# Expert loop: second-layer weight and bias reloads move from the SP queue to the ACT queue, and first-layer prefetch on SP gets a new gate

A Trainium2 kernel in raw Bass, reviewed for correctness before it was run.

## The reference

~~~python
import numpy as np
import jax
import jax.numpy as jnp
def _softmax(x, axis=-1):
    return jax.nn.softmax(x, axis=axis)
def _gelu(x):
    return jax.nn.gelu(x, approximate=True)
def _silu(x):
    return jax.nn.silu(x)
def _sigmoid(x):
    return jax.nn.sigmoid(x)
def _layernorm(x, axis=-1, eps=1e-05):
    m = jnp.mean(x, axis=axis, keepdims=True)
    v = jnp.var(x, axis=axis, keepdims=True)
    return (x - m) / jnp.sqrt(v + eps)
def _scatter_add(tgt, idx, src, axis=0):
    return tgt.at[idx].add(src)
def _segment_sum(src, seg, n):
    return jax.ops.segment_sum(src, seg, n)
kernel_name = 'mk_perceiver_d1_seqx_r2_53ed5f'
def setup_inputs(seed: int=0):
    np.random.seed(seed)
    _w = jnp.asarray
    def _rec_inputs():
        import jax
        import jax.numpy as jnp
        _rk = jax.random.key(seed)
        x = 7.22e-05 + 1 * jax.random.normal(jax.random.fold_in(_rk, 1), (8, 64, 512), jnp.float32)
        _lenS = 64 - jax.random.randint(jax.random.fold_in(_rk, 7), (8,), 0, max(1, 64 // 4) + 1, jnp.int32)
        _lenS2 = 1601 - jax.random.randint(jax.random.fold_in(_rk, 8), (8,), 0, max(1, 1601 // 4) + 1, jnp.int32)
        _ctx_1024P = jax.random.normal(jax.random.fold_in(_rk, 11), (8, 16, 512), jnp.float32)
        _ctx_1024c = jax.random.dirichlet(jax.random.fold_in(_rk, 511), 0.3 * jnp.ones((16,), jnp.float32), (8, 1601))
        _ctx_1024t = jnp.einsum('bsk,bkd->bsd', _ctx_1024c, _ctx_1024P)
        _ctx_1024t = _ctx_1024t * jax.lax.rsqrt(jnp.mean(jnp.square(_ctx_1024t)) + 1e-12) * 0.953939
        ctx_1024 = 4.13588e-05 + 0.999923 * (_ctx_1024t + 0.3 * jax.random.normal(jax.random.fold_in(_rk, 611), (8, 1601, 512), jnp.float32))
        return (x, ctx_1024)
    x, ctx_1024 = _rec_inputs()
    def _L0_xattn_setup():
        import jax, jax.numpy as jnp
        import numpy as np
        D_MODEL = 512
        NHEAD = 16
        key = jax.random.key(seed)
        ks = jax.random.split(key, 11)
        B, S, D = (4, 1024, D_MODEL)
        scale = 1.0 / np.sqrt(D)
        inp = {'q': jax.random.normal(ks[0], (B, S, D), jnp.float32), 'k': jax.random.normal(ks[1], (B, S, D), jnp.float32), 'v': jax.random.normal(ks[2], (B, S, D), jnp.float32), 'Wq': jax.random.normal(ks[3], (D, D), jnp.float32) * scale, 'bq': jnp.zeros((D,), jnp.float32), 'Wk': jax.random.normal(ks[4], (D, D), jnp.float32) * scale, 'bk': jnp.zeros((D,), jnp.float32), 'Wv': jax.random.normal(ks[5], (D, D), jnp.float32) * scale, 'bv': jnp.zeros((D,), jnp.float32), 'Wo': jax.random.normal(ks[6], (D, D), jnp.float32) * scale, 'bo': jnp.zeros((D,), jnp.float32)}
        return inp
    _L0_xattn_all = _L0_xattn_setup()
    _L0_xattn_in = {k: v for k, v in _L0_xattn_all.items() if k in ('Wq', 'bq', 'Wk', 'bk', 'Wv', 'bv', 'Wo', 'bo')}
    del _L0_xattn_all
    def _L0_attn_setup():
        import jax, jax.numpy as jnp
        import numpy as np
        B, N, D, H = (4, 1024, 512, 8)
        HD = D // H
        TEMPER = 1.0
        LN_EPS = 1e-05
        def _leaky(x):
            return jnp.where(x > 0, x, 0.01 * x)
        key = jax.random.key(seed)
        ks = jax.random.split(key, 6)
        return {'h': jax.random.normal(ks[0], (B, N, D), dtype=jnp.float32), 'Wl': jax.random.normal(ks[1], (D, D), dtype=jnp.float32) * D ** (-0.5), 'Wr': jax.random.normal(ks[2], (D, D), dtype=jnp.float32) * D ** (-0.5), 'att_l': jax.random.normal(ks[3], (1, HD), dtype=jnp.float32) * HD ** (-0.5), 'att_r': jax.random.normal(ks[4], (1, HD), dtype=jnp.float32) * HD ** (-0.5), 'Wf': jax.random.normal(ks[5], (D, D), dtype=jnp.float32) * D ** (-0.5), 'ln_gamma': jnp.ones((D,), dtype=jnp.float32), 'ln_beta': jnp.zeros((D,), dtype=jnp.float32)}
    _L0_attn_all = _L0_attn_setup()
    _L0_attn_in = {k: v for k, v in _L0_attn_all.items() if k in ('Wl', 'Wr', 'att_l', 'att_r', 'Wf', 'ln_gamma', 'ln_beta')}
    del _L0_attn_all
    def _L0_ffn_setup():
        import jax, jax.numpy as jnp
        import numpy as np
        DIM = 512
        HIDDEN = 2048
        N_EXPERTS = 8
        K = 2
        TEMP = 1.0
        def _expert_ffn(xf, wa, ba, wb, bb):
            h = xf @ wa.T + ba
            h1, h2 = jnp.split(h, 2, axis=-1)
            h = jax.nn.silu(h1) * h2
            return h @ wb.T + bb
        key = jax.random.key(seed)
        ks = jax.random.split(key, 7)
        s = 0.02
        x = jax.random.normal(ks[0], (4, 1024, DIM), dtype=jnp.float32)
        router_w = jax.random.normal(ks[1], (N_EXPERTS, DIM), dtype=jnp.float32) * s
        router_b = jnp.zeros((N_EXPERTS,), dtype=jnp.float32)
        w1 = jax.random.normal(ks[2], (N_EXPERTS, 2 * HIDDEN, DIM), dtype=jnp.float32) * s
        b1 = jnp.zeros((N_EXPERTS, 2 * HIDDEN), dtype=jnp.float32)
        w2 = jax.random.normal(ks[3], (N_EXPERTS, DIM, HIDDEN), dtype=jnp.float32) * s
        b2 = jnp.zeros((N_EXPERTS, DIM), dtype=jnp.float32)
        return {'x': x, 'router_w': router_w, 'router_b': router_b, 'w1': w1, 'b1': b1, 'w2': w2, 'b2': b2}
    _L0_ffn_all = _L0_ffn_setup()
    _L0_ffn_in = {k: v for k, v in _L0_ffn_all.items() if k in ('router_w', 'router_b', 'w1', 'b1', 'w2', 'b2')}
    del _L0_ffn_all
    return {'x': x, 'ctx_1024': ctx_1024, 'L0_xattn_Wq': _L0_xattn_in['Wq'], 'L0_xattn_bq': _L0_xattn_in['bq'], 'L0_xattn_Wk': _L0_xattn_in['Wk'], 'L0_xattn_bk': _L0_xattn_in['bk'], 'L0_xattn_Wv': _L0_xattn_in['Wv'], 'L0_xattn_bv': _L0_xattn_in['bv'], 'L0_xattn_Wo': _L0_xattn_in['Wo'], 'L0_xattn_bo': _L0_xattn_in['bo'], 'L0_attn_Wl': _L0_attn_in['Wl'], 'L0_attn_Wr': _L0_attn_in['Wr'], 'L0_attn_att_l': _L0_attn_in['att_l'], 'L0_attn_att_r': _L0_attn_in['att_r'], 'L0_attn_Wf': _L0_attn_in['Wf'], 'L0_attn_ln_gamma': _L0_attn_in['ln_gamma'], 'L0_attn_ln_beta': _L0_attn_in['ln_beta'], 'L0_ffn_router_w': _L0_ffn_in['router_w'], 'L0_ffn_router_b': _L0_ffn_in['router_b'], 'L0_ffn_w1': _L0_ffn_in['w1'], 'L0_ffn_b1': _L0_ffn_in['b1'], 'L0_ffn_w2': _L0_ffn_in['w2'], 'L0_ffn_b2': _L0_ffn_in['b2']}
def reference(x, ctx_1024, L0_xattn_Wq, L0_xattn_bq, L0_xattn_Wk, L0_xattn_bk, L0_xattn_Wv, L0_xattn_bv, L0_xattn_Wo, L0_xattn_bo, L0_attn_Wl, L0_attn_Wr, L0_attn_att_l, L0_attn_att_r, L0_attn_Wf, L0_attn_ln_gamma, L0_attn_ln_beta, L0_ffn_router_w, L0_ffn_router_b, L0_ffn_w1, L0_ffn_b1, L0_ffn_w2, L0_ffn_b2):
    import jax
    import jax.numpy as jnp
    def _L0_xattn_ref(q, k, v, Wq, bq, Wk, bk, Wv, bv, Wo, bo):
        import jax, jax.numpy as jnp
        import numpy as np
        D_MODEL = 512
        NHEAD = 16
        qp = jnp.einsum('bsd,ed->bse', q, Wq) + bq
        kp = jnp.einsum('bsd,ed->bse', k, Wk) + bk
        vp = jnp.einsum('bsd,ed->bse', v, Wv) + bv
        scale = 1.0 / np.sqrt(D_MODEL / NHEAD)
        scores = jnp.einsum('bqd,bkd->bqk', qp, kp) * scale
        attn = jax.nn.softmax(scores, axis=-1)
        out = jnp.einsum('bqk,bkd->bqd', attn, vp)
        return jnp.einsum('bsd,ed->bse', out, Wo) + bo
    def _L0_attn_ref(h, Wl, Wr, att_l, att_r, Wf, ln_gamma, ln_beta):
        import jax, jax.numpy as jnp
        import numpy as np
        B, N, D, H = (4, 1024, 512, 8)
        HD = D // H
        TEMPER = 1.0
        LN_EPS = 1e-05
        def _leaky(x):
            return jnp.where(x > 0, x, 0.01 * x)
        b, n, d = h.shape
        fl = (h @ Wl.T).reshape(b, n, H, HD).transpose(0, 2, 1, 3)
        fr = (h @ Wr.T).reshape(b, n, H, HD).transpose(0, 2, 1, 3)
        sl = jnp.einsum('bhnd,d->bhn', _leaky(fl), att_l[0])
        sr = jnp.einsum('bhnd,d->bhn', _leaky(fr), att_r[0])
        score = (sl[:, :, :, None] + sr[:, :, None, :]) / TEMPER
        p = jax.nn.softmax(score, axis=-1)
        ctx = jnp.einsum('bhnm,bhmd->bhnd', p, fr)
        h_sa = ctx.transpose(0, 2, 1, 3).reshape(b, n, d)
        fh = h_sa @ Wf.T
        y = h + fh
        mu = jnp.mean(y, axis=-1, keepdims=True)
        var = jnp.mean(jnp.square(y - mu), axis=-1, keepdims=True)
        return (y - mu) * jax.lax.rsqrt(var + LN_EPS) * ln_gamma + ln_beta
    def _L0_ffn_ref(x, router_w, router_b, w1, b1, w2, b2):
        import jax, jax.numpy as jnp
        import numpy as np
        DIM = 512
        HIDDEN = 2048
        N_EXPERTS = 8
        K = 2
        TEMP = 1.0
        def _expert_ffn(xf, wa, ba, wb, bb):
            h = xf @ wa.T + ba
            h1, h2 = jnp.split(h, 2, axis=-1)
            h = jax.nn.silu(h1) * h2
            return h @ wb.T + bb
        b, t, d = x.shape
        logits = (x @ router_w.T + router_b) / TEMP
        topk_val, topk_idx = jax.lax.top_k(logits, K)
        weights = jax.nn.softmax(topk_val, axis=-1)
        xf = x.reshape(-1, d)
        outs = jax.vmap(_expert_ffn, in_axes=(None, 0, 0, 0, 0))(xf, w1, b1, w2, b2)
        outs = jnp.transpose(outs, (1, 0, 2))
        idx = topk_idx.reshape(-1, K)
        gathered = jnp.take_along_axis(outs, idx[:, :, None], axis=1)
        combined = (gathered * weights.reshape(-1, K, 1)).sum(axis=1)
        return combined.reshape(b, t, d)
    x = x + _L0_xattn_ref(_layernorm(x, axis=-1), ctx_1024, ctx_1024, L0_xattn_Wq, L0_xattn_bq, L0_xattn_Wk, L0_xattn_bk, L0_xattn_Wv, L0_xattn_bv, L0_xattn_Wo, L0_xattn_bo)
    x = x + _L0_attn_ref(_layernorm(x, axis=-1), L0_attn_Wl, L0_attn_Wr, L0_attn_att_l, L0_attn_att_r, L0_attn_Wf, L0_attn_ln_gamma, L0_attn_ln_beta)
    x = x + _L0_ffn_ref(_layernorm(x, axis=-1), L0_ffn_router_w, L0_ffn_router_b, L0_ffn_w1, L0_ffn_b1, L0_ffn_w2, L0_ffn_b2)
    return x
_drawn_inputs = setup_inputs
def setup_inputs(seed=0):
    import zlib
    import numpy as np
    out = dict(_drawn_inputs(seed))
    spreads = {'L0_xattn_bq': (0.0, 0.1),
     'L0_xattn_bk': (0.0, 0.8),
     'L0_xattn_bv': (0.0, 0.1),
     'L0_xattn_bo': (0.0, 0.1),
     'L0_attn_ln_gamma': (1.0, 0.2),
     'L0_attn_ln_beta': (0.0, 0.1),
     'L0_ffn_router_b': (0.0, 0.541),
     'L0_ffn_b1': (0.0, 0.8),
     'L0_ffn_b2': (0.0, 0.1)}
    factors = {'L0_attn_Wl': 8.0, 'L0_attn_att_l': 8.0}
    for name, (base, spread) in spreads.items():
        noise = np.random.default_rng([zlib.crc32(name.encode()), seed]).standard_normal(out[name].shape)
        drawn = base * np.exp(spread * noise) if base else spread * noise
        out[name] = jnp.asarray(drawn.astype(out[name].dtype))
    for name, factor in factors.items():
        out[name] = (out[name] * factor).astype(out[name].dtype)
    return out
~~~

## The kernel before

This version passed the check below.

Parts that the change does not touch are left out, as marked.

~~~python
import concourse.bass as bass
from concourse import mybir
from contextlib import ExitStack
F32 = mybir.dt.float32
I32 = mybir.dt.int32
U32 = mybir.dt.uint32
ALU = mybir.AluOpType
ACT = mybir.ActivationFunctionType
AX = mybir.AxisListType
P = 128
B, S, D = 8, 64, 512
KEYS = 1601
TOK = B * S
T = TOK // P
KD = D // P
JF = KEYS // P
REST = KEYS - JF * P
J = JF + 1
H, HD = 8, 64
E, FF = 8, 2048
M2 = FF // P
W = 64
CH_MAX = 2 * TOK // W + E
PAIRS = B // 2
NC = (KEYS + 511) // 512
NCOLS = [min(512, KEYS - n * 512) for n in range(NC)]
PIECES = 4
SCALE = 1.0 / float(D / 16) ** 0.5
EPS = 1e-5
LOWEST = -3.0e38
class Order:
    def __init__(self, eng, sem, base=0):
        self.eng, self.sem, self.base, self.n = eng, sem, base, 0
    def step(self, ins):
        self.n += 1
        ins.then_inc(self.sem, 1)
        return self.n
    def settle(self, n=None):
        self.eng.wait_ge(self.sem, self.base + (self.n if n is None else n))
    def link(self, ins):
        self.step(ins)
        self.settle()
def perceiver_layer(nc, x, ctx_in, ctxT_in_, wq, bq, wk, bk, wv, bv, wo, bo, wl, wr, att_l, att_r, wf, gamma, beta,
                    rw, rb, w1, b1, w2, b2, out):
    es = ExitStack()
    def sem(name):
        return es.enter_context(nc.semaphore(name))
    with es:
        NW1 = M2 * 2 * KD * P
        NW2 = M2 * D
        NARENA = 53170
        arena = es.enter_context(nc.sbuf_tensor("arena", [P, NARENA], F32))
        psum = es.enter_context(nc.psum_tensor("psum", [P, 8 * 512], F32))
        bank = [psum[:, i * 512:(i + 1) * 512] for i in range(8)]
        base_i = es.enter_context(nc.sbuf_tensor("base_i", [P, 2, E + 1], I32))
        dest_i = es.enter_context(nc.sbuf_tensor("dest_i", [P, 2, T], I32))
        rows_in = nc.dram_tensor("rows_in", [(CH_MAX + 2) * W, D], F32, kind="Internal").ap()
        rows_out = nc.dram_tensor("rows_out", [(CH_MAX + 2) * W, D], F32, kind="Internal").ap()
        def area(start, *shape):
# ... lines 60 to 64 left out
            if len(shape) == 1:
                return v
            names = "abcd"[:len(shape)]
            return v.rearrange(f"p ({' '.join(names)}) -> p {' '.join(names)}",
                               **dict(zip(names[1:], shape[1:])))
        W1A, W2A, W1B = 0, NW1, NW1 + NW2
        w1buf = [area(W1A, PIECES, 2, KD, 512), area(W1B, PIECES, 2, KD, 512)]
        w2buf = area(W2A, M2, D)
        NT = 2 * KD * KEYS
        NCTX = J * D
# ... lines 75 to 77 left out
        def take(*shape):
# ... lines 79 to 82 left out
            at += n
            return area(at - n, *shape)
        wv_s, wo_s, wl_s, wr_s, wf_s = (take(KD, D) for _ in range(5))
        wq_s, wk_s, xnT = wl_s, wr_s, wf_s
# ... lines 87 to 134 left out
        at = shared
        b1_s = [take(PIECES, 512) for _ in range(2)]
        cols = take(D)
        b2_s = [cols[0:W, :], take(D)[0:W, :]]
        yrow = cols[W:P, :]
        xg = take(D)[0:W, :]
        xgT = take(KD, W)
        glu = [xn[:, 2, :], take(512)]
        hid = [xn[:, 3, :], take(512)]
        hidT = xn[:, 0:2, :].rearrange("p u (c n) -> p u c n", c=4)
        endD = at
        assert max(endB, endC, endD) <= NARENA, (endB, endC, endD)
        got = area(W1A, 2, T, D)
        x_in = [sem(f"x_in{t}") for t in range(T)]
        wqk_in = sem("wqk_in")
        small_in = sem("small_in")
        wide_in, gb_in = sem("bo_in"), sem("gamma_beta_in")
        ctxT_in = [sem(f"ctxT_in{n}") for n in range(NC)]
        ctx_in_s = sem("ctx_in")
        wc_in = sem("wc_in")
        const_ok = sem("const_ok")
        p_order, v_order, a_order = sem("p_order"), sem("v_order"), sem("a_order")
        var_ok = [sem(f"var{n}_ok") for n in range(4)]
        rstd_ok = [sem(f"rstd{n}_ok") for n in range(4)]
        xn_ok, xb_ok = sem("xn_ok"), sem("xb_ok")
        xt_done, xnT_ok = sem("xt_done"), sem("xnT_ok")
        q_done, qT_ok = sem("q_done"), sem("qT_ok")
        qk_done, qkT_ok = sem("qk_done"), sem("qkT_ok")
        bkq_done, bkq_ok = sem("bkq_done"), sem("bkq_ok")
        qp_ok, sc_done, row_order, nb_ok, exp_ok = sem("qp_ok"), sem("sc_done"), sem("row_order"), sem("nb_ok"), sem("exp_ok")
        prt_done, prT_ok = sem("prt_done"), sem("prT_ok")
        av_done, rec_ok, ao_ok, at_done, aT_ok = sem("av_done"), sem("rec_ok"), sem("ao_ok"), sem("at_done"), sem("aT_ok")
        wvo_in, bv_ok, bvo_done, bo_ok = sem("wvo_in"), sem("bv_ok"), sem("bvo_done"), sem("bo_ok")
        wvo_done, wvo_ok, x1b_ok = sem("wvo_done"), sem("wvo_ok"), sem("x1b_ok")
        o_done, x1_ok = sem("o_done"), sem("x1_ok")
        h_ok, ht_done, hT_ok = sem("h_ok"), sem("ht_done"), sem("hT_ok")
        fl_done, fr_done, fr_ok = sem("fl_done"), sem("fr_done"), sem("fr_ok")
        side_order, sr_ok, srT_done, mxl_ok, srm_done = sem("side_order"), sem("sr_ok"), sem("srT_done"), sem("mxl_ok"), sem("srm_done")
        spread_ok, st_done, arg_ok, pexp_ok = sem("spread_ok"), sem("st_done"), sem("arg_ok"), sem("pexp_ok")
        pden_done, pn_ok, hs_done, hsT_ok = sem("pden_done"), sem("pn_ok"), sem("hs_done"), sem("hsT_ok")
        wf_done = sem("wf_done")
        n_order, y_free = sem("n_order"), sem("y_free")
        xn2_ok, x2t_done, xT_ok = sem("xn2_ok"), sem("x2t_done"), sem("xT_ok")
        lg_done, top_ok, ew_ok, hot_ok, rank_done = sem("lg_done"), sem("top_ok"), sem("ew_ok"), sem("hot_ok"), sem("rank_done")
        base_ok, dest_ok, gate_ok = sem("base_ok"), sem("dest_ok"), sem("gate_ok")
        zero_ok, filled = sem("zero_ok"), sem("filled")
        scattered = sem("scattered")
        w1_in = [[sem(f"w1_in{i}_{n}") for n in range(PIECES)] for i in range(2)]
        w2_in = [sem(f"w2_in{n}") for n in range(2)]
        bias_in = [sem(f"bias_in{i}") for i in range(2)]
        xg_in, xgt_done, xgT_ok = sem("xg_in"), sem("xgt_done"), sem("xgT_ok")
        up_done, lin_ok, silu_ok, hid_ok = sem("up_done"), sem("lin_ok"), sem("silu_ok"), sem("hid_ok")
        hidt_done, hidT_ok, down_done = sem("hidt_done"), sem("hidT_ok"), sem("down_done")
        sum_order, yrow_ok, y_stored = sem("sum_order"), sem("yrow_ok"), sem("y_stored")
        got_in = [sem(f"got_in{t}") for t in range(T)]
        res_ok, stored = sem("res_ok"), sem("stored")
        passed = {e.engine: sem(f"passed_{n}") for n, e in (("pe", nc.tensor), ("pool", nc.gpsimd), ("dve", nc.vector))}
        block = es.enter_context(nc.Block())
        def hold(eng, sem_, value):
            eng.wait_ge(sem_, value)
            eng.sem_inc(passed[eng.engine], 1)
        def chunk_range(eng, e):
            lo = eng.value_load(base_i[0:1, 0, bass.ds(e, 1)], min_val=0, max_val=CH_MAX - 1)
            hi = eng.value_load(base_i[0:1, 0, bass.ds(e + 1, 1)], min_val=1, max_val=CH_MAX)
            return lo, hi
        @block.sync
        def _(sp):
            for t in range(T):
                sp.dma_start(xres[:, t, :], x[t * P:(t + 1) * P, :]).then_inc(x_in[t], 16)
            sp.dma_start(wq_s, wq).then_inc(wqk_in, 16)
            sp.dma_start(wk_s, wk).then_inc(wqk_in, 16)
            def load_turned(i, n):
                o_ = n * 2 * KD * 512
                w_ = 2 * KD * NCOLS[n]
                sp.dma_start(ctxT[n].rearrange("p a k c -> p (a k c)"),
                             ctxT_in_[bass.ds(i, 1), :, o_:o_ + w_].rearrange("o p c -> (o p) c")).then_inc(ctxT_in[n], 16)
            def load_rows(i):
                for a_ in range(2):
                    rows = ctx_in[bass.ds(i * 2 + a_, 1), :, :].rearrange("o k d -> (o k) d")
                    sp.dma_start(ctx[a_][:, 0:JF, :],
                                 rows[0:JF * P, :].rearrange("(p j) d -> p j d", j=JF)).then_inc(ctx_in_s, 16)
                    sp.dma_start(ctx[a_][0:REST, JF, :], rows[JF * P:KEYS, :]).then_inc(ctx_in_s, 16)
            for n in range(NC):
                load_turned(0, n)
            sp.dma_start(wv_s, wv).then_inc(wvo_in, 16)
            sp.dma_start(wo_s, wo).then_inc(wvo_in, 16)
            load_rows(0)
            sp.wait_ge(bkq_done, 1)
            for src, dst in ((wl, wl_s), (wr, wr_s), (wf, wf_s)):
                sp.dma_start(dst, src).then_inc(wc_in, 16)
            with sp.Fori(1, PAIRS) as i:
                for n in range(NC):
                    sp.wait_ge(sc_done, i * NC + (n + 1 - NC))
                    load_turned(i, n)
                sp.wait_ge(av_done, i)
                load_rows(i)
            def load_biases(e, r):
                for a_ in range(2):
                    sp.dma_start(b1_s[r][a_ * W:(a_ + 1) * W, :, :].rearrange("p q c -> p (q c)"),
                                 b1[bass.ds(e, 1), a_, :].rearrange("o c -> (o c)").partition_broadcast(W)).then_inc(bias_in[r], 16)
                sp.dma_start(b2_s[r], b2[bass.ds(e, 1), :].rearrange("o c -> (o c)").partition_broadcast(W)).then_inc(bias_in[r], 16)
            def load_weights(e, r, pieces, last=None):
                for n in pieces:
                    if last is not None:
                        sp.wait_ge(up_done, last * PIECES + (n + 1))
                    sp.dma_start(w1buf[r][:, n, :, :, :].rearrange("p a k c -> p (a k c)"),
                                 w1[bass.ds(e, 1), :, n * (NW1 // PIECES):(n + 1) * (NW1 // PIECES)].rearrange("o p c -> (o p) c"))\
                      .then_inc(w1_in[r][n], 16)
            def load_down(e):
                for n in range(2):
                    sp.dma_start(w2buf[:, n * (M2 // 2):(n + 1) * (M2 // 2), :].rearrange("p m d -> p (m d)"),
                                 w2[bass.ds(e, 1), :, n * (NW2 // 2):(n + 1) * (NW2 // 2)].rearrange("o p c -> (o p) c"))\
                      .then_inc(w2_in[n], 16)
            sp.wait_ge(const_ok, 1)
            wide_zeros = zeros.unsqueeze(1).to_broadcast([P, (CH_MAX + 2) * W * D // (P * P), P])
            for table in (rows_in, rows_out):
                sp.dma_start(table.rearrange("(p m) (k c) -> p (m k) c", p=P, c=P), wide_zeros).then_inc(filled, 16)
            sp.wait_ge(av_done, PAIRS)
            load_weights(0, 0, range(PIECES))
            load_down(0)
            sp.wait_ge(o_done, T)
            load_weights(1, 1, [0])
            sp.wait_ge(fr_done, T)
            load_weights(1, 1, [1])
            sp.wait_ge(wf_done, T)
            load_weights(1, 1, [2])
            sp.wait_ge(lg_done, T)
            sp.wait_ge(filled, 32)
            sp.wait_ge(xg_in, 16)
            load_weights(1, 1, [3])
            sp.wait_ge(base_ok, 1)
            with sp.Fori(0, E // 2 - 1) as ep:
                for r in range(2):
                    _, hi = chunk_range(sp, ep * 2 + r)
                    last = sp.value_load(base_i[0:1, 1, bass.ds(ep * 2 + (r + 1), 1)], min_val=0, max_val=CH_MAX - 1)
                    load_weights(ep * 2 + (r + 2), r, range(0, 2), last)
                    sp.wait_ge(down_done, hi)
                    load_down(ep * 2 + (r + 1))
                    sp.wait_ge(yrow_ok, hi)
                    load_biases(ep * 2 + (r + 2), r)
                    load_weights(ep * 2 + (r + 2), r, range(2, PIECES), last)
            _, hi = chunk_range(sp, E - 2)
            sp.wait_ge(down_done, hi)
            load_down(E - 1)
            for t in range(T):
                sp.wait_ge(res_ok, 2 * (t + 1))
                sp.dma_start(out[t * P:(t + 1) * P, :], xres[:, t, :]).then_inc(stored, 16)
            sp.wait_ge(stored, 16 * T)
        @block.gpsimd
        def _(pool):
            g = nc.gpsimd
            o = Order(pool, p_order)
            o.link(g.memset(ident, 0.0))
            o.link(g.memset(ones, 1.0))
            o.link(g.memset(same, 0.0))
            o.link(g.memset(below, 1.0))
            o.link(g.memset(place, 0.0))
            o.link(g.memset(half, -0.5))
            o.link(g.memset(tri.rearrange("p a b -> p (a b)"), 0.0))
            for e in range(E):
                o.link(g.memset(iota[:, e:e + 1], float(e)))
            for n in range(7):
                o.link(g.memset(over[:, n:n + 1], float(W * (n + 1))))
            o.settle()
            o.link(g.affine_select(out=ident, in_=ident, compare_op=ALU.not_equal, fill=1.0, base=0,
                                   pattern=[[-1, P]], channel_multiplier=1))
            o.link(g.affine_select(out=below, in_=below, compare_op=ALU.is_ge, fill=0.0, base=-1,
                                   pattern=[[1, P]], channel_multiplier=-1))
            o.link(g.affine_select(out=place, in_=place, compare_op=ALU.not_equal, fill=1.0, base=0,
                                   pattern=[[-1, S]], channel_multiplier=1))
            o.link(g.affine_select(out=place, in_=place, compare_op=ALU.not_equal, fill=1.0, base=-S,
                                   pattern=[[-1, S]], channel_multiplier=1))
            for i in range(2):
                o.link(g.memset(same[i * S:(i + 1) * S, i * S:(i + 1) * S], 1.0))
            for e in range(1, E + 1):
                o.link(g.memset(tri[:, e, 0:e], 1.0))
            g.memset(zeros, 0.0).then_inc(const_ok, 1)
            def layer_rstd(kind, n, col):
                pool.wait_ge(var_ok[kind], n + 1)
                g.tensor_tensor(rstd[:, col:col + 1], mv[:, col, 1:2], half, ALU.pow).then_inc(rstd_ok[kind], 1)
            for n in range(T):
                layer_rstd(0, n, n)
            pool.wait_ge(small_in, 16 * 7)
            g.tensor_copy(bv_w, bv_s.unsqueeze(2).to_broadcast([P, KD, P])).then_inc(bv_ok, 1)
            def queries(i):
                g.tensor_copy(qp, qkT[:, :, bass.ds(i * P, P)]).then_inc(qp_ok, 1)
            def tile_rows(ap, t):
                return ap[:, bass.ds(t, 1), :].rearrange("p o d -> p (o d)")
            def tile_c(t, more):
                layer_rstd(1, t, 1)
                if more:
                    pool.wait_ge(sc_done, t * NC + 2 * NC)
                    queries(t + 2)
                pool.wait_ge(h_ok, t + 1)
                rows = tile_rows(xres, t)
                g.tensor_tensor(rows, rows, beta_s, ALU.add).then_inc(x1b_ok, 1)
                layer_rstd(2, t, 2)
                layer_rstd(3, t, 3)
            pool.wait_ge(qkT_ok, KD)
            queries(0)
            pool.wait_ge(sc_done, NC)
            queries(1)
            pool.wait_ge(bo_ok, 1)
            pool.wait_ge(xn_ok, T)
            for t in range(T):
                g.tensor_tensor(xres[:, t, :], xres[:, t, :], bo_s, ALU.add).then_inc(xb_ok, 1)
            pool.wait_ge(gb_in, 32)
            with pool.Fori(0, PAIRS - 2) as t:
                tile_c(t, True)
            tile_c(PAIRS - 2, False)
# ... lines 345 to 348 left out
            for k in range(2):
                for t in range(T):
                    pool.indirect_dma_start(
                        out=rows_in, out_offset=bass.IndirectOffsetOnAxis(ap=dest_i[:, k, t:t + 1].bitcast(U32), axis=0),
                        in_=xn[:, t, :], in_offset=None).then_inc(scattered, 16)
            pool.wait_ge(gate_ok, 1)
# ... lines 355 to 357 left out
            pool.wait_ge(zero_ok, 1)
            pool.dma_start(rows_out[(CH_MAX + 1) * W:(CH_MAX + 2) * W, :], yrow).then_inc(y_stored, 16)
            pool.wait_ge(base_ok, 1)
            total = pool.value_load(base_i[0:1, 0, E:E + 1], min_val=1, max_val=CH_MAX)
            with pool.Fori(0, total) as c:
                pool.wait_ge(xgt_done, c + 1)
                pool.dma_start(xg, rows_in[bass.ds(c * W + W, W), :]).then_inc(xg_in, 16)
                pool.wait_ge(yrow_ok, c + 1)
                pool.dma_start(rows_out[bass.ds(c * W, W), :], yrow).then_inc(y_stored, 16)
            hold(pool, y_stored, (total + 1) * 16)
            for t in range(T):
                for k in range(2):
                    pool.indirect_dma_start(
                        out=got[:, k, t, :], out_offset=None, in_=rows_out,
                        in_offset=bass.IndirectOffsetOnAxis(ap=dest_i[:, k, t:t + 1].bitcast(U32), axis=0)).then_inc(got_in[t], 16)
        @block.scalar
        def _(act):
# ... lines 375 to 377 left out
            act.dma_start(rw_s, rw).then_inc(small_in, 16)
            act.dma_start(bo_s, bo.partition_broadcast(P)).then_inc(wide_in, 16)
            act.dma_start(rb_s, rb.partition_broadcast(P)).then_inc(small_in, 16)
            act.dma_start(attl_s, att_l.partition_broadcast(P)).then_inc(small_in, 16)
            act.dma_start(attr_s, att_r.partition_broadcast(P)).then_inc(small_in, 16)
            act.dma_start(gamma_s, gamma.partition_broadcast(P)).then_inc(gb_in, 16)
            act.dma_start(beta_s, beta.partition_broadcast(P)).then_inc(gb_in, 16)
            for t in range(T):
                act.wait_ge(xt_done, t + 1)
                a.activation(xnT[:, :, t * P:(t + 1) * P], bank[2 + t][:, :].rearrange("p (k c) -> p k c", k=KD),
                             ACT.Copy).then_inc(xnT_ok, 1)
            act.wait_ge(small_in, 16 * 7)
            for m in range(KD):
                act.wait_ge(q_done, m + 1)
                a.activation(qT[:, m, :], bank[(0, 1, 6, 7)[m]][:, :], ACT.Identity,
                             bias=bq_s[:, m:m + 1]).then_inc(qT_ok, 1)
            for m in range(KD):
                act.wait_ge(qk_done, m + 1)
                a.activation(qkT[:, m, :], bank[2 + m][:, :], ACT.Copy).then_inc(qkT_ok, 1)
            act.wait_ge(bkq_done, 1)
            a.activation(bkq, bank[0][:, 0:T], ACT.Copy).then_inc(bkq_ok, 1)
            def wide_exp(i):
                act.wait_ge(nb_ok, i + 1)
                a.activation(pr, psum[:, 0:KEYS], ACT.Exp, bias=nb, scale=SCALE, accum_out=den).then_inc(exp_ok, 1)
            def turned_exps(i):
                for n in range(NC):
                    act.wait_ge(prt_done, i * NC + (n + 1))
                    if n < NC - 1:
                        ins = a.activation(prT[:, 4 * n:4 * n + 4, :], bank[n].rearrange("p (j c) -> p j c", j=4), ACT.Copy)
                    else:
                        ins = a.activation(prT[0:REST, JF, :], bank[n][0:REST, 0:P], ACT.Copy)
                    ins.then_inc(prT_ok, 1)
            def turned(dst, src, done, n, ok):
                act.wait_ge(done, n)
                a.activation(dst, src.rearrange("p (k c) -> p k c", k=KD), ACT.Copy).then_inc(ok, 1)
            def turned_x2(t):
                turned(x2T[:, :, t * P:(t + 1) * P], bank[t], x2t_done, t + 1, xT_ok)
            def right_side(t):
                act.wait_ge(fr_done, t + 1)
                a.activation(fr, bank[7], ACT.Copy).then_inc(fr_ok, 1)
            def heads(t):
                act.wait_ge(arg_ok, t + 1)
                a.activation(att_p, att_p, ACT.Exp).then_inc(pexp_ok, 1)
                act.wait_ge(hs_done, t + 1)
                for b_ in range(2):
                    ins = a.activation(hsT[:, :, b_ * S:(b_ + 1) * S], bank[6 + b_][:, 0:KD * S].rearrange("p (k c) -> p k c", k=KD), ACT.Copy)
                ins.then_inc(hsT_ok, 1)
            wide_exp(0)
            act.wait_ge(wvo_done, KD)
            for m in range(KD):
                a.activation(wvo[:, m, :], bank[4 + m], ACT.Copy).then_inc(wvo_ok, 1)
            turned_exps(0)
            turned(aT, bank[7], at_done, 1, aT_ok)
            with act.Fori(1, PAIRS) as i:
                turned(hT, bank[5], ht_done, i, hT_ok)
                wide_exp(i)
                right_side(i - 1)
                turned_exps(i)
                heads(i - 1)
                turned(aT, bank[7], at_done, i + 1, aT_ok)
            for t in range(T - 1):
                turned_x2(t)
            turned(hT, bank[5], ht_done, T, hT_ok)
            right_side(PAIRS - 1)
            heads(PAIRS - 1)
            turned_x2(T - 1)
            act.wait_ge(top_ok, 1)
            a.activation(ew, ew, ACT.Exp).then_inc(ew_ok, 1)
            act.wait_ge(gate_ok, 1)
            act.wait_ge(scattered, 16 * 2 * T)
            for e in range(2):
                for a_ in range(2):
                    act.dma_start(b1_s[e][a_ * W:(a_ + 1) * W, :, :].rearrange("p q c -> p (q c)"),
                                  b1[e, a_, :].partition_broadcast(W)).then_inc(bias_in[e], 16)
                act.dma_start(b2_s[e], b2[e, :].partition_broadcast(W)).then_inc(bias_in[e], 16)
            act.wait_ge(base_ok, 1)
            total = act.value_load(base_i[0:1, 0, E:E + 1], min_val=1, max_val=CH_MAX)
            with act.Fori(0, total) as c:
                for u in range(2):
                    act.wait_ge(lin_ok, c * 2 + (u + 1))
                    a.activation(glu[u], glu[u], ACT.Silu).then_inc(silu_ok, 1)
                    act.wait_ge(hidt_done, c * 2 + (u + 1))
                    a.activation(hidT[:, u, :, :], bank[5 + u][:, :].rearrange("p (c n) -> p c n", c=4),
                                 ACT.Copy).then_inc(hidT_ok, 1)
        @block.tensor
        def _(pe):
            mm = nc.tensor.matmul
            def tr(dst, src, n=P):
                return nc.tensor.transpose(dst, src, ident[0:n, 0:n])
            def blocks(dst, lhs, rhs):
                for k in range(KD):
                    ins = mm(dst, lhs(k), rhs(k), start=(k == 0), stop=(k == KD - 1))
                return ins
            pe.wait_ge(const_ok, 1)
            for t in range(T):
                pe.wait_ge(xn_ok, t + 1)
                for k in range(KD):
                    ins = tr(bank[2 + t][:, k * P:(k + 1) * P], xn[:, t, k * P:(k + 1) * P])
                ins.then_inc(xt_done, 1)
            pe.wait_ge(xnT_ok, T)
            pe.wait_ge(wqk_in, 32)
            for m in range(KD):
                blocks(bank[(0, 1, 6, 7)[m]][:, :], lambda k: wq_s[:, k, m * P:(m + 1) * P], lambda k: xnT[:, k, :])\
                    .then_inc(q_done, 1)
            pe.wait_ge(qT_ok, KD)
            for m in range(KD):
                blocks(bank[2 + m][:, :], lambda k: wk_s[:, k, m * P:(m + 1) * P], lambda k: qT[:, k, :])\
                    .then_inc(qk_done, 1)
            for t in range(T):
                ins = blocks(bank[0][:, t:t + 1], lambda k: qT[:, k, t * P:(t + 1) * P], lambda k: bk_s[:, k:k + 1])
            ins.then_inc(bkq_done, 1)
            pe.wait_ge(qkT_ok, KD)
            pe.wait_ge(bkq_ok, 1)
            def scores(i, n):
                hold(pe, ctxT_in[n], i * 16 + 16)
                for k in range(KD):
                    for a_ in range(2):
                        ins = mm(psum[a_ * S:(a_ + 1) * S, n * 512:n * 512 + NCOLS[n]], qp[:, k, a_ * S:(a_ + 1) * S],
                                 ctxT[n][:, a_, k, :], start=(k == 0), stop=(k == KD - 1))
                ins.then_inc(sc_done, 1)
            def turn_exps(i):
                hold(pe, exp_ok, i + 1)
                for n in range(NC):
                    for j in range(4 * n, min(4 * n + 4, J)):
                        w_ = REST if j == JF else P
                        ins = tr(bank[n][0:w_, (j % 4) * P:(j % 4 + 1) * P], pr[:, j * P:j * P + w_])
                    ins.then_inc(prt_done, 1)
            def weigh(i, js):
                for j in js:
                    if j == 0:
                        hold(pe, ctx_in_s, i * 64 + 64)
                    if j % 4 == 0:
                        hold(pe, prT_ok, i * NC + (j // 4 + 1))
                    w_ = REST if j == JF else P
                    for a_ in range(2):
                        ins = mm(bank[4][a_ * S:(a_ + 1) * S, :], prT[0:w_, j, a_ * S:(a_ + 1) * S], ctx[a_][0:w_, j, :],
                                 start=(j == 0), stop=(j == J - 1))
                    if j == J - 1:
                        ins.then_inc(av_done, 1)
            def turn(dst, src, ok, n, done):
                hold(pe, ok, n)
                for k in range(KD):
                    ins = tr(dst[:, k * P:(k + 1) * P], src[:, k * P:(k + 1) * P])
                ins.then_inc(done, 1)
            def project(dst, lhsT, w_, ok, n, done):
                hold(pe, ok, n)
# ... lines 524 to 609 left out
            pe.wait_ge(wc_in, 16 * 3)
            with pe.Fori(1, PAIRS) as i:
                step_bc(i, True, True)
            step_bc(PAIRS, False, True)
# ... lines 614 to 626 left out
            def up(r, q):
                for k in range(KD):
                    for a_ in range(2):
                        ins = mm(bank[q][a_ * W:(a_ + 1) * W, :], xgT[:, k, :], w1buf[r][:, q, a_, k, :],
                                 start=(k == 0), stop=(k == KD - 1))
                ins.then_inc(up_done, 1)
            def turn_hidden(c, u):
                pe.wait_ge(hid_ok, c * 2 + (u + 1))
                for n in range(4):
                    ins = tr(bank[5 + u][:, n * P:(n + 1) * P], hid[u][:, n * P:(n + 1) * P])
                ins.then_inc(hidt_done, 1)
            def down(u, n):
                for a_ in range(2):
                    ins = mm(bank[4][a_ * W:(a_ + 1) * W, :], hidT[:, u, n, a_ * W:(a_ + 1) * W],
                             w2buf[:, (u * 4 + n) * 2 + a_, :], start=(u == 0 and n == 0), stop=(u == 1 and n == 3))
                if u == 1 and n == 3:
                    ins.then_inc(down_done, 1)
            turn_rows(16)
            with pe.Fori(0, E // 2) as ep:
                for r in range(2):
                    lo, hi = chunk_range(pe, ep * 2 + r)
                    with pe.Fori(lo, hi) as c:
                        hold(pe, xgT_ok, c + 1)
                        for q in range(PIECES):
                            hold(pe, w1_in[r][q], ep * 16 + 16)
                            up(r, q)
                            if q == 2:
                                turn_hidden(c, 0)
                        hold(pe, w2_in[0], ep * 32 + (16 * r + 16))
                        hold(pe, hidT_ok, c * 2 + 1)
                        for n in range(4):
                            down(0, n)
                            if n == 2:
                                turn_hidden(c, 1)
                        turn_rows(c * 16 + 32)
                        hold(pe, w2_in[1], ep * 32 + (16 * r + 16))
                        hold(pe, hidT_ok, c * 2 + 2)
                        for n in range(4):
                            down(1, n)
        @block.vector
        def _(dve):
# ... lines 668 to 675 left out
            def normalise(kind, n, col, dst, src):
                dve.wait_ge(rstd_ok[kind], n + 1)
                return v.tensor_scalar(dst, src, mv[:, col, 0:1], rstd[:, col:col + 1], ALU.subtract, ALU.mult)
            for t in range(T):
                dve.wait_ge(x_in[t], 16)
# ... lines 681 to 684 left out
            def tile_rows(ap, t):
                return ap[:, bass.ds(t, 1), :].rearrange("p o d -> p (o d)")
            def row_max(i):
                ob = Order(dve, row_order, i * 3)
                ob.link(v.tensor_copy(bkq1, bkq[:, bass.ds(i, 1)]))
                hold(dve, sc_done, i * NC + NC)
                ob.link(v.tensor_reduce(mx, psum[:, 0:KEYS], AX.X, ALU.max))
# ... lines 692 to 771 left out
            dve.wait_ge(gb_in, 32)
            with dve.Fori(1, PAIRS) as i:
                t = i - 1
                add_cross(t)
# ... lines 776 to 818 left out
            o.link(v.tensor_scalar(basef[:, 1, :], basef[:, 0, :], -1.0, None, ALU.add))
            v.tensor_copy(base_i[:, :, :], basef).then_inc(base_ok, 1)
            o.link(v.tensor_scalar(chs, basef[:, 0, 0:E], float(W), None, ALU.mult))
            o.link(v.tensor_tensor(rank, bank[5][:, 0:T * E].rearrange("p (t e) -> p t e", t=T), wideT(chs), ALU.add))
# ... lines 823 to 834 left out
            v.tensor_copy(xgT, turned_rows).then_inc(xgT_ok, 1)
            with dve.Fori(0, E // 2) as ep:
                for r in range(2):
                    lo, hi = chunk_range(dve, ep * 2 + r)
                    hold(dve, bias_in[r], ep * 48 + 48)
                    with dve.Fori(lo, hi) as c:
                        oc = Order(dve, sum_order, c * 3)
                        for u in range(2):
                            hold(dve, up_done, c * PIECES + (2 * u + 1))
                            v.tensor_tensor(glu[u], bank[2 * u][:, :], b1_s[r][:, 2 * u, :], ALU.add).then_inc(lin_ok, 1)
                            hold(dve, up_done, c * PIECES + (2 * u + 2))
                            oc.link(v.tensor_tensor(hid[u], bank[2 * u + 1][:, :], b1_s[r][:, 2 * u + 1, :], ALU.add))
                            dve.wait_ge(silu_ok, c * 2 + (u + 1))
                            v.tensor_tensor(hid[u], hid[u], glu[u], ALU.mult).then_inc(hid_ok, 1)
                        dve.wait_ge(xgt_done, c + 2)
                        v.tensor_copy(xgT, turned_rows).then_inc(xgT_ok, 1)
                        dve.wait_ge(y_stored, c * 16 + 16)
                        hold(dve, down_done, c + 1)
                        oc.link(v.tensor_tensor(yrow, bank[4][0:W, :], b2_s[r], ALU.add))
                        v.tensor_tensor(yrow, bank[4][W:P, :], yrow, ALU.add).then_inc(yrow_ok, 1)
            for t in range(T):
                dve.wait_ge(got_in[t], 32)
# ... lines 857 to 861 left out
def kernel(**inputs):
    import numpy as np
    import concourse.bacc as bacc
    from concourse.bass_utils import run_bass_kernel_spmd
    a = {k: np.asarray(v) for k, v in inputs.items()}
    def cols(vec):
        return vec.reshape(-1, P).T
    def rows_of(mat):
        return mat.reshape(-1, P, mat.shape[1]).transpose(1, 0, 2)
    w1 = a["L0_ffn_w1"].reshape(E, 2, 2, 2, 512, KD, P)
    b1 = a["L0_ffn_b1"].reshape(E, 2, 2, 2, 512)
    w2 = a["L0_ffn_w2"].reshape(E, D, 2, 2, 4, P)
    c = a["ctx_1024"]
    head = c[:, :JF * P].reshape(B, P, JF, D).transpose(0, 3, 2, 1).reshape(B, D, JF * P)
# ... lines 876 to 878 left out
    arrays = {
# ... lines 880 to 889 left out
        "rw": rows_of(a["L0_ffn_router_w"].T), "rb": a["L0_ffn_router_b"],
        "w1": w1.transpose(0, 6, 3, 1, 2, 5, 4).reshape(E, P, PIECES * 2 * KD * 512),
        "b1": b1.transpose(0, 2, 3, 1, 4).reshape(E, 2, PIECES * 512),
        "w2": w2.transpose(0, 5, 3, 4, 2, 1).reshape(E, P, M2 * D),
        "b2": a["L0_ffn_b2"],
    }
    nc = bacc.Bacc("TRN2", target_bir_lowering=False, num_devices=1)
    ins, args = {}, []
    for name, arr in arrays.items():
        arr = np.ascontiguousarray(arr)
        ins[f"in_{name}"] = arr
        args.append(nc.dram_tensor(f"in_{name}", arr.shape, mybir.dt.from_np(arr.dtype), kind="ExternalInput").ap())
    args.append(nc.dram_tensor("out", (TOK, D), F32, kind="ExternalOutput").ap())
    perceiver_layer(nc, *args)
    r = run_bass_kernel_spmd(nc, [ins], core_ids=[0])
    return r.results[0]["out"].reshape(B, S, D)
~~~

## The change

The reloads of `w2buf` and of the per-expert biases leave the SP stream, so SP only prefetches first-layer weights for the expert two ahead. The ACT stream now walks expert by expert. After each expert's chunks it waits for the last down projection and issues the next `w2` load, then refills the bias slot once the last output row block is added. SP waits for the first chunk of the current expert to finish before it prefetches.

~~~diff
--- before.py
+++ after.py
@@ -196,8 +196,18 @@
         def chunk_range(eng, e):
             lo = eng.value_load(base_i[0:1, 0, bass.ds(e, 1)], min_val=0, max_val=CH_MAX - 1)
             hi = eng.value_load(base_i[0:1, 0, bass.ds(e + 1, 1)], min_val=1, max_val=CH_MAX)
             return lo, hi
+        def load_down(eng, e):
+            for n in range(2):
+                eng.dma_start(w2buf[:, n * (M2 // 2):(n + 1) * (M2 // 2), :].rearrange("p m d -> p (m d)"),
+                             w2[bass.ds(e, 1), :, n * (NW2 // 2):(n + 1) * (NW2 // 2)].rearrange("o p c -> (o p) c"))\
+                  .then_inc(w2_in[n], 16)
+        def load_biases(eng, e, r):
+            for a_ in range(2):
+                eng.dma_start(b1_s[r][a_ * W:(a_ + 1) * W, :, :].rearrange("p q c -> p (q c)"),
+                             b1[bass.ds(e, 1), a_, :].rearrange("o c -> (o c)").partition_broadcast(W)).then_inc(bias_in[r], 16)
+            eng.dma_start(b2_s[r], b2[bass.ds(e, 1), :].rearrange("o c -> (o c)").partition_broadcast(W)).then_inc(bias_in[r], 16)
         @block.sync
         def _(sp):
             for t in range(T):
                 sp.dma_start(xres[:, t, :], x[t * P:(t + 1) * P, :]).then_inc(x_in[t], 16)
@@ -227,32 +237,22 @@
                     sp.wait_ge(sc_done, i * NC + (n + 1 - NC))
                     load_turned(i, n)
                 sp.wait_ge(av_done, i)
                 load_rows(i)
-            def load_biases(e, r):
-                for a_ in range(2):
-                    sp.dma_start(b1_s[r][a_ * W:(a_ + 1) * W, :, :].rearrange("p q c -> p (q c)"),
-                                 b1[bass.ds(e, 1), a_, :].rearrange("o c -> (o c)").partition_broadcast(W)).then_inc(bias_in[r], 16)
-                sp.dma_start(b2_s[r], b2[bass.ds(e, 1), :].rearrange("o c -> (o c)").partition_broadcast(W)).then_inc(bias_in[r], 16)
             def load_weights(e, r, pieces, last=None):
                 for n in pieces:
                     if last is not None:
                         sp.wait_ge(up_done, last * PIECES + (n + 1))
                     sp.dma_start(w1buf[r][:, n, :, :, :].rearrange("p a k c -> p (a k c)"),
                                  w1[bass.ds(e, 1), :, n * (NW1 // PIECES):(n + 1) * (NW1 // PIECES)].rearrange("o p c -> (o p) c"))\
                       .then_inc(w1_in[r][n], 16)
-            def load_down(e):
-                for n in range(2):
-                    sp.dma_start(w2buf[:, n * (M2 // 2):(n + 1) * (M2 // 2), :].rearrange("p m d -> p (m d)"),
-                                 w2[bass.ds(e, 1), :, n * (NW2 // 2):(n + 1) * (NW2 // 2)].rearrange("o p c -> (o p) c"))\
-                      .then_inc(w2_in[n], 16)
             sp.wait_ge(const_ok, 1)
             wide_zeros = zeros.unsqueeze(1).to_broadcast([P, (CH_MAX + 2) * W * D // (P * P), P])
             for table in (rows_in, rows_out):
                 sp.dma_start(table.rearrange("(p m) (k c) -> p (m k) c", p=P, c=P), wide_zeros).then_inc(filled, 16)
             sp.wait_ge(av_done, PAIRS)
             load_weights(0, 0, range(PIECES))
-            load_down(0)
+            load_down(sp, 0)
             sp.wait_ge(o_done, T)
             load_weights(1, 1, [0])
             sp.wait_ge(fr_done, T)
             load_weights(1, 1, [1])
@@ -264,19 +264,12 @@
             load_weights(1, 1, [3])
             sp.wait_ge(base_ok, 1)
             with sp.Fori(0, E // 2 - 1) as ep:
                 for r in range(2):
-                    _, hi = chunk_range(sp, ep * 2 + r)
+                    lo, _ = chunk_range(sp, ep * 2 + r)
                     last = sp.value_load(base_i[0:1, 1, bass.ds(ep * 2 + (r + 1), 1)], min_val=0, max_val=CH_MAX - 1)
-                    load_weights(ep * 2 + (r + 2), r, range(0, 2), last)
-                    sp.wait_ge(down_done, hi)
-                    load_down(ep * 2 + (r + 1))
-                    sp.wait_ge(yrow_ok, hi)
-                    load_biases(ep * 2 + (r + 2), r)
-                    load_weights(ep * 2 + (r + 2), r, range(2, PIECES), last)
-            _, hi = chunk_range(sp, E - 2)
-            sp.wait_ge(down_done, hi)
-            load_down(E - 1)
+                    sp.wait_ge(yrow_ok, lo + 1)
+                    load_weights(ep * 2 + (r + 2), r, range(PIECES), last)
             for t in range(T):
                 sp.wait_ge(res_ok, 2 * (t + 1))
                 sp.dma_start(out[t * P:(t + 1) * P, :], xres[:, t, :]).then_inc(stored, 16)
             sp.wait_ge(stored, 16 * T)
@@ -450,16 +443,30 @@
                     act.dma_start(b1_s[e][a_ * W:(a_ + 1) * W, :, :].rearrange("p q c -> p (q c)"),
                                   b1[e, a_, :].partition_broadcast(W)).then_inc(bias_in[e], 16)
                 act.dma_start(b2_s[e], b2[e, :].partition_broadcast(W)).then_inc(bias_in[e], 16)
             act.wait_ge(base_ok, 1)
-            total = act.value_load(base_i[0:1, 0, E:E + 1], min_val=1, max_val=CH_MAX)
-            with act.Fori(0, total) as c:
-                for u in range(2):
-                    act.wait_ge(lin_ok, c * 2 + (u + 1))
-                    a.activation(glu[u], glu[u], ACT.Silu).then_inc(silu_ok, 1)
-                    act.wait_ge(hidt_done, c * 2 + (u + 1))
-                    a.activation(hidT[:, u, :, :], bank[5 + u][:, :].rearrange("p (c n) -> p c n", c=4),
-                                 ACT.Copy).then_inc(hidT_ok, 1)
+            def expert(e):
+                lo, hi = chunk_range(act, e)
+                with act.Fori(lo, hi) as c:
+                    for u in range(2):
+                        act.wait_ge(lin_ok, c * 2 + (u + 1))
+                        a.activation(glu[u], glu[u], ACT.Silu).then_inc(silu_ok, 1)
+                        act.wait_ge(hidt_done, c * 2 + (u + 1))
+                        a.activation(hidT[:, u, :, :], bank[5 + u][:, :].rearrange("p (c n) -> p c n", c=4),
+                                     ACT.Copy).then_inc(hidT_ok, 1)
+                return hi
+            def next_down(e, hi):
+                act.wait_ge(down_done, hi)
+                load_down(act, e + 1)
+            with act.Fori(0, E // 2 - 1) as ep:
+                for r in range(2):
+                    hi = expert(ep * 2 + r)
+                    next_down(ep * 2 + r, hi)
+                    act.wait_ge(yrow_ok, hi)
+                    load_biases(act, ep * 2 + (r + 2), r)
+            hi = expert(E - 2)
+            next_down(E - 2, hi)
+            expert(E - 1)
         @block.tensor
         def _(pe):
             mm = nc.tensor.matmul
             def tr(dst, src, n=P):
~~~

## The check

The check is the build for the chip, then a run in the instruction-level simulator with its race detector on. The run must end, and the outputs must be finite and agree with the reference within bounds. The ways it can end:

A. it passes
B. a data race: two accesses to the same memory (SBUF, PSUM or DRAM) that nothing orders, a PSUM bank conflict among them
C. a semaphore race: a wait that different increments can meet, or an increment or clear that is not ordered with a wait and can change what the wait sees
D. deadlock or hang: instructions wait on each other for ever, whether the build finds the cycle, the simulator stops, or the run times out
E. NaN or inf turns up in an output or on the way
F. wrong values: finite, but they differ from the reference by more than the check allows
G. a read of memory that was never written or still holds another tile's data, or an access out of bounds
H. the build refuses the kernel: no space, an operand or instruction that the hardware rules do not allow, or a check of the builder such as low-precision accumulation
I. the chip stops the program with an error

## The review, before the run

The new dependences sit in the expert phase, so each moved transfer is traced there. Write e = `ep * 2 + r`, with chunks `lo`..`hi-1`. `min_val=1` on `hi`, the seven `over` thresholds and `CH_MAX = 24` suggest at least one chunk per expert, and the unchanged PE and DVE loops rely on the same table.

**`w2buf` and `w2_in`.**
- SP loads expert 0. ACT loads e+1 after `act.wait_ge(down_done, hi)`.
- `down_done` rides on the last matmul of a chunk, so every PE read of `w2buf` for e is over.
- Before that matmul PE held both `w2_in[0]` and `w2_in[1]` at `ep * 32 + (16 * r + 16)`, which is 16(e+1). The earlier load, SP's first one included, had therefore landed.
- ACT issues loads for experts 1..6 in the loop and 7 in `next_down(E - 2, hi)`. Each semaphore ends at 128, and PE's last wait is 3·32+32 = 128.
- Two queues feed this semaphore, but the PE chain orders them. `bias_in` was already fed from two queues in the passing version.

**Biases and `bias_in`.**
- ACT refills slot r after `act.wait_ge(yrow_ok, hi)`. DVE's reads of `b1_s[r]` and `b2_s[r]` for e precede that increment.
- Three DMAs make 48 per refill and DVE waits for `ep * 48 + 48`. The final value is 192 for each slot, which matches.
- `b2_s[0]` and `yrow` share columns but not partitions, so a refill does not touch the row block Pool is storing.

**`w1buf` and `w1_in`.**
- Each piece still waits for `up_done >= last * PIECES + (n + 1)`, with `last = hi - 1`. That covers the last reader of piece n and PE's earlier hold on `w1_in[r][n]`.
- The removed `down_done` and `yrow_ok, hi` waits protected the other two buffers, not this one.

**Deadlock.** This deserves the least trust, since ACT now blocks between experts and also feeds both PE and DVE.
- ACT leaves `expert(e)` only after producing both `hidT` halves of chunk `hi-1`. PE can then finish `down`, because `w2` for e was issued earlier, and `down_done` reaches `hi`.
- `yrow_ok` reaching `hi` needs `xgt_done` at c+2 and `y_stored` at c·16+16. The first comes from PE's `turn_rows`, issued before `down(1, n)`, with the matching `xg` load issued by Pool in trip c. The second comes from Pool's earlier stores. None of these needs ACT to enter the next expert.
- PE may run `up` for the next expert and DVE may wait on `silu_ok`. Both resume when ACT returns.
- SP's `sp.wait_ge(yrow_ok, lo + 1)` needs `w1`, `w2` and biases of e. For experts from 2 on, `w1` was issued by SP two steps earlier, and experts 0 and 1 were loaded before the loop; the biases, and `w2` from expert 1 on, come from ACT without waiting on this SP step. With a one-chunk expert the wait only delays the prefetch.

**ACT against PSUM and SBUF partners.** The body is unchanged: `lin_ok`, `hidt_done`, `silu_ok` and `hidT_ok` counts use the global chunk index `c`. The nested ranges 0..`hi_0`, `hi_0`..`hi_1` and so on cover 0..total exactly once. `turn_hidden` still overwrites bank 5+u only after PE has waited for the previous `hidT_ok`.

**Indices and registers.** `ep` runs 0..2. Bias loads reach expert 2·2+3 = 7 and looped `w2` loads reach 6. `hi` is used after its loop, as Pool already does with `total`. `act.wait_ge(base_ok, 1)` precedes every `value_load` on ACT. DMA with a register offset is new on this queue in this kernel. The Trainium skill page "DMA: Bandwidth & Descriptors" puts plain DMAs from SP and ACT on the same hardware path, so a refusal is unlikely.

**Tail.** `got` aliases `w1buf[0]` piece 0, last read by expert 6. Pool's `y_stored` hold still precedes the gather. Output stores wait on `res_ok` as before. Shapes, layouts and arithmetic do not change.

Chances: A 0.91, B 0.02, C 0.02, D 0.02, E 0.003, F 0.007, G 0.005, H 0.01, I 0.005.

Forecast: A

## The result

The version passed the check.

## Which parts matter

Each of these was run through the same check:

- the change without its part at lines 231 to 235 (from `def load_biases(e, r):`) of the kernel before: passed the check
- the change without its part at lines 454 to 461 (from `total = act.value_load(base_i[0:1, 0, E:E + 1], min_val=1, max_val=CH_`) of the kernel before: deadlocked ("DeadlockException: Deadlock detected! / simulate(): machine quiescent with 7 timeline(s) still parked — deadlock: /   core 0 I-1484: parked on SemWait { wait: SyncWait { sync_type: semaphore, id: 201, ant_name: Some("w2_in0"), wait_mode: sem_ge_reg, wait_value: None, wait_reg: Some("PE_tmp_1481") }, receive_overhead_ns: 12 }")

## Why

The change moves who issues two kinds of DMA. It holds because every buffer reuse still waits for its last reader, and every semaphore still receives the total that the unchanged PE and DVE waits expect. Write e = `ep * 2 + r`, with chunks `lo` to `hi - 1`.

**`w2buf` and `w2_in`.** SP issues expert 0 with `load_down(sp, 0)`. ACT issues e+1 after `act.wait_ge(down_done, hi)`.
- The increment of `down_done` sits on the last `down` matmul of a chunk, so PE has finished reading expert e.
- PE held both `w2_in` semaphores at `ep * 32 + (16 * r + 16)` before those matmuls. The previous load had therefore landed, and one load at a time is in flight per semaphore, although two queues feed it.
- SP adds 16, and ACT adds 16 for each of experts 1 to 7: 128 in all. PE's last wait is 3·32 + 32 = 128.

The second run with a part left out bears on this. With the old ACT loop kept, SP no longer reloads `w2buf` and nobody else does. By count `w2_in[0]` stops at 16, and the first larger demand is expert 1's 32. The tool reports a wait parked on `w2_in0` with a `PE_tmp` register as its value. The value itself is not printed.

**Biases.** `act.wait_ge(yrow_ok, hi)` follows DVE's last reads of `b1_s[r]` and `b2_s[r]` for e. Each refill is three DMAs, 48 in all, and each slot is filled four times. That makes 192, which is DVE's last `ep * 48 + 48`.

**Order inside the ACT stream.** `expert(...)` comes before `next_down(...)`. In each chunk the PE code reaches its `hidT_ok` holds before the matmul that raises `down_done`, and ACT supplies `hidT_ok` inside `expert`. At `down_done`, ACT therefore waits for work whose inputs from ACT it has already produced. If `next_down` for e came before `expert` for e, ACT would wait for `down_done` while DVE waited for `silu_ok` and PE for `hid_ok`, a cycle (not run).

ACT's next wait, `yrow_ok` at `hi`, needs `xgt_done` at c+2 and `y_stored` at c·16+16. PE's `turn_rows`, with Pool's `xg` load of trip c, gives the first. Pool's earlier stores give the second. Neither needs ACT in the next expert.

**`w1buf`.** Each piece still waits for `up_done` at `last * PIECES + (n + 1)`, which protects the buffer by itself. The new `sp.wait_ge(yrow_ok, lo + 1)` only delays the prefetch. It cannot close a cycle: for experts from 2 on, SP issued the `w1` of e two steps earlier, and experts 0 and 1 were loaded before the loop. ACT's loads for e do not depend on this SP step.

**ACT's ranges.** The nested loops cover 0 to total once and use the global `c`, so `lin_ok`, `hidt_done`, `silu_ok` and `hidT_ok` keep their old counts.

Keeping SP's old `load_biases` definition passed. After the change nothing in SP calls it, so that run shows only that its removal has no effect.

The evidence does not settle two things. No run drops the new SP gate, or loosens a wait such as `hi` to `lo`. No timing is shown, so whether the `w2` transfer gets ahead of bulk traffic is open.

## On a chip

No chip run is shown, so real DMA timing and any speed gain remain open. The Trainium skill page "DMA: Bandwidth & Descriptors" says that DMAs issued from SP and ACT run on the same 16 engines and interleave, so the move changes when transfers are issued rather than giving them separate bandwidth. Correctness rests on the full completion counts, which the page says are what shows that all data has landed.

## The review in hindsight

The forecast was right. The deciding steps were the totals, 128 for each `w2_in` semaphore and 192 for each `bias_in` slot, and the liveness trace. That trace showed that ACT leaves `expert(e)` "only after producing both `hidT` halves of chunk `hi-1`", so the wait on `down_done` can be met.

The review gave least trust to deadlock, since ACT now both feeds PE and blocks between experts. The run that kept the old ACT loop did deadlock, on `w2_in0`. It did so through a missing producer, though, not through the ordering cycle the review examined, so it supports the count more directly than the liveness argument.

One claim stayed an inference: at least one chunk per expert was said to be what `min_val=1`, the thresholds and `CH_MAX` "suggest". The line that computes the chunk table is left out, so this is no fault of the review.

## What to carry to other kernels

When a reload moves from one engine's stream to another, recount its completion semaphore across both issuers, first fill included, and compare the total with the consumer's last wait. If the old issuer's call goes and the new one is missing, the consumer parks on that semaphore, as the run with the old ACT loop did. If the new issuer also feeds the consumer it waits on, check that it has produced everything for that stage before the wait. For a semaphore fed from two queues, check that the consumer's wait for one load comes before the event that allows the next.
